# A change to a kernel

A Trainium2 kernel in raw Bass. Each change is traced through the code before it is run; then its result is given, and at the end why.

## The inputs

From the reference program:

~~~python
kernel_name = 'mk_conv_seq_d2_conv_nchw512_r2_c2f2f8'
_drawn_inputs = setup_inputs
def setup_inputs(seed: int=0):
    np.random.seed(seed)
    _w = jnp.asarray
    def _rec_inputs():
        import jax
        import jax.numpy as jnp
        _gk = jax.random.key(seed)
        x = -0.0002928 + 1 * jax.random.normal(jax.random.fold_in(_gk, 1), (8, 256, 32, 32), jnp.float32)
        return x
    x = _rec_inputs()
    def _L0_conv_setup():
        import jax, jax.numpy as jnp
        import numpy as np
        NUM_HEADS = 8
        NUM_GROUPS = 32
        EPS = 1e-05
        key = jax.random.key(seed)
        ks = jax.random.split(key, 7)
        B, C, Hs, Ws = (8, 256, 32, 32)
        x = jax.random.normal(ks[0], (B, C, Hs, Ws), jnp.float32)
        gn_w = 1.0 + 0.02 * jax.random.normal(ks[1], (C,), jnp.float32)
        gn_b = 0.02 * jax.random.normal(ks[2], (C,), jnp.float32)
        qkv_w = 0.02 * jax.random.normal(ks[3], (3 * C, C), jnp.float32)
        qkv_b = 0.02 * jax.random.normal(ks[4], (3 * C,), jnp.float32)
        proj_w = 0.02 * jax.random.normal(ks[5], (C, C), jnp.float32)
        proj_b = 0.02 * jax.random.normal(ks[6], (C,), jnp.float32)
        return {'x': x, 'gn_w': gn_w, 'gn_b': gn_b, 'qkv_w': qkv_w, 'qkv_b': qkv_b, 'proj_w': proj_w, 'proj_b': proj_b}
    _L0_conv_all = _L0_conv_setup()
    _L0_conv_in = {k: v for k, v in _L0_conv_all.items() if k in ('gn_w', 'gn_b', 'qkv_w', 'qkv_b', 'proj_w', 'proj_b')}
    del _L0_conv_all
    def _L1_conv_setup():
        import jax, jax.numpy as jnp
        import numpy as np
        key = jax.random.key(seed)
        k1, k2, k3, k4, k5 = jax.random.split(key, 5)
        B, C, H, W = (4, 256, 32, 32)
        Cq = C // 8
        x = jax.random.normal(k1, (B, C, H, W), dtype=jnp.float32)
        Wq = jax.random.normal(k2, (Cq, C), dtype=jnp.float32) * (1.0 / np.sqrt(C))
        Wk = jax.random.normal(k3, (Cq, C), dtype=jnp.float32) * (1.0 / np.sqrt(C))
        Wv = jax.random.normal(k4, (C, C), dtype=jnp.float32) * (1.0 / np.sqrt(C))
        gamma = jax.random.normal(k5, (1,), dtype=jnp.float32) * 0.1
        return {'x': x, 'Wq': Wq, 'Wk': Wk, 'Wv': Wv, 'gamma': gamma}
    _L1_conv_all = _L1_conv_setup()
    _L1_conv_in = {k: v for k, v in _L1_conv_all.items() if k in ('Wq', 'Wk', 'Wv', 'gamma')}
    del _L1_conv_all
    return {'x': x, 'L0_conv_gn_w': _L0_conv_in['gn_w'], 'L0_conv_gn_b': _L0_conv_in['gn_b'], 'L0_conv_qkv_w': _L0_conv_in['qkv_w'], 'L0_conv_qkv_b': _L0_conv_in['qkv_b'], 'L0_conv_proj_w': _L0_conv_in['proj_w'], 'L0_conv_proj_b': _L0_conv_in['proj_b'], 'L1_conv_Wq': _L1_conv_in['Wq'], 'L1_conv_Wk': _L1_conv_in['Wk'], 'L1_conv_Wv': _L1_conv_in['Wv'], 'L1_conv_gamma': _L1_conv_in['gamma']}
def setup_inputs(seed=0):
    import zlib
    import numpy as np
    out = dict(_drawn_inputs(seed))
    spreads = {}
    factors = {'L0_conv_gn_w': 8.0,
     'L0_conv_gn_b': 8.0,
     'L0_conv_qkv_w': 8.0,
     'L0_conv_qkv_b': 8.0,
     'L0_conv_proj_w': 7.49,
     'L0_conv_proj_b': 49.869}
    for name, (base, spread) in spreads.items():
        noise = np.random.default_rng([zlib.crc32(name.encode()), seed]).standard_normal(out[name].shape)
        drawn = base * np.exp(spread * noise) if base else spread * noise
        out[name] = jnp.asarray(drawn.astype(out[name].dtype))
    for name, factor in factors.items():
        out[name] = (out[name] * factor).astype(out[name].dtype)
    return out
~~~

## The kernel

This version passes the check below. Parts that the changes do not touch are left out, as marked.

~~~python
from contextlib import ExitStack
import concourse.bass as bass
from concourse import mybir
F32 = mybir.dt.float32
F32R = mybir.dt.float32r
I32 = mybir.dt.int32
ACT = mybir.ActivationFunctionType
ALU = mybir.AluOpType
AX = mybir.AxisListType
P = 128
B, C, T = 8, 256, 1024
KT = C // P
HEADS, CH = 8, 32
GROUPS = 2
GH = HEADS // GROUPS
HALF = T // 2
SB = T // P
QUARTER = T // 4
EPS = 1e-5
NEWTON = 3
SCALE = float(CH) ** -0.25
HI_HI_LO = 3 * CH
ROWS = HI_HI_LO + 2
L0_UNITS, L1_UNITS = 64, 8
SLOTS = L0_UNITS + L1_UNITS
STACK_DMAS = 6 * GH
PRING = 6
L1_AT = 48
PIECES, PIECES1 = 4, 2
PIECE = HALF // PIECES
def spread(plan, start, end, entries):
    for i, e in enumerate(entries):
        plan[start + i * (end - start) // len(entries)].append(e)
def max_entries(g, c):
    return [("M", g, c, j, tb, h) for j in range(GH) for tb in range(4) for h in range(2)] + [("MC", g, c), ("T", g, c)]
def plan_of(kind):
    plan = [[] for _ in range(SLOTS)]
    before, after = kind != "first", kind in ("first", "steady")
    chunk = {(g, c): max_entries(g, c) for g in range(GROUPS) for c in range(2)}
    maxima1 = [("M1", tb, h) for tb in range(SB) for h in range(2)] + [("MC1",), ("T1",)]
    qk = [[("QK", t, g, n) if n < 2 else ("HL", t, g) for t in range(2) for n in range(3)] for g in range(GROUPS)]
    early = 16
    def sums(g, c, at):
        plan[at].append(("SUM", g, c))
        for p in range(PIECES):
            plan[at + 1 + p].append(("R", g, c, p))
    def sums1():
        for c in range(4):
            at = L1_AT + 4 + 2 * c
            plan[at].append(("SUM1", c))
            for p in range(PIECES1):
                plan[at + 1 + p].append(("R1", c, p))
    if kind == "prologue":
        plan[0] = [("BN", 0), ("BN", 1), ("AGG",), ("G1",), ("G2",), ("NORM",), ("H", 0), ("H", 1)]
        plan[1] = qk[0]
        plan[2] = [e for e in qk[1] if e[0] == "QK"]
        plan[3] = chunk[0, 0] + [("HL", 0, 1), ("HL", 1, 1)]
# ... lines 58 to 71 left out
        spread(plan, 28, 29, [("VT1", 0)])
        spread(plan, 33, 47, [("VT1", q) for q in range(1, 4)])
    spread(plan, 3, 7, [("VT", 1, q) for q in range(2)])
    if after:
        for at, e in ((10, ("BN", 0)), (12, ("BN", 1)), (14, ("AGG",)), (15, ("G1",)), (16, ("G2",)), (17, ("NORM",)),
                      (19, ("H", 0)), (20, ("H", 1))):
            plan[at].append(e)
        spread(plan, 24, 36, [e for e in qk[0] if e[0] == "QK"])
        spread(plan, 34, 38, [("HL", t, 0) for t in range(2)])
        spread(plan, 58, 64, qk[1][:3])
        spread(plan, 64, 70, qk[1][3:])
        spread(plan, 42, 43, [("VT", 0, 0)])
        spread(plan, 57, 58, [("VT", 0, 1)])
    for ci, n in enumerate((14, 30, 46)):
        for pair in range(2):
            plan[n + 1 + pair].append(("A", ci, pair))
    sums(0, 0, 18)
    sums(0, 1, 35)
    sums(1, 0, 50)
    if before:
        sums1()
    spread(plan, 0, 9, chunk[0, 1][early:])
    spread(plan, 9, 27, chunk[1, 0])
    if before:
        spread(plan, 21, 43, maxima1)
    spread(plan, 27, 46, chunk[1, 1])
    if after:
        spread(plan, 46, 62, chunk[0, 0])
        spread(plan, 63, 72, chunk[0, 1][:early])
    return plan
NO_BANK = ("MC", "MC1", "BN", "AGG", "NORM", "H", "HL", "A", "R", "R1")
SCALAR_USES = ("QK", "VT", "VT1", "SUM", "SUM1")
def attention(nc, x, qkv_wT, qkv_b, gn_w, gn_b, proj_wT, proj_b, wqT, wkT, wvT, gamma, ident_in, gavg_in, out):
    x_v = x.rearrange("b (k p) t -> b p k t", p=P)
    out_v = out.rearrange("b (k p) t -> b p k t", p=P)
    kinds = ("prologue", "first", "steady", "last", "epilogue")
    plans = {k: plan_of(k) for k in kinds}
    banks = {k: [e for slot in plans[k] for e in slot if e[0] not in NO_BANK] for k in kinds}
    place = {k: {e: i for i, e in enumerate(banks[k])} for k in kinds}
    users = {"w": lambda e: True, "a": lambda e: e[0] in SCALAR_USES, "d": lambda e: e[0] not in SCALAR_USES}
    size = {u: {k: sum(map(of, banks[k])) for k in kinds} for u, of in users.items()}
    turn = {k: {e: sum(map(users["a" if e[0] in SCALAR_USES else "d"], banks[k][:i + 1]))
                for i, e in enumerate(banks[k])} for k in kinds}
    def w_base(kind, b, user="w"):
        n = size[user]
        if kind == "prologue":
            return 0
        if kind == "first":
            return n["prologue"]
        steady = n["prologue"] + n["first"] - n["steady"]
        if kind == "epilogue":
            return steady + n["steady"] * (B - 1) + n["last"]
        return n["steady"] * b + steady
    with ExitStack() as ctx:
        def sb(name, shape, dt=F32):
            return ctx.enter_context(nc.sbuf_tensor(name, shape, dt))
        def sem(name):
            return ctx.enter_context(nc.semaphore(name))
# ... lines 130 to 138 left out
        outb = sb("outb", [P, KT])
        gam = sb("gam", [P, 1])
        ident = sb("ident", [P, P])
        gavg = sb("gavg", [P, P])
        ones = sb("ones", [P, P])
        xa = sb("xa", [P, KT, T])
        h = sb("h", [P, KT, T])
        y = sb("y", [P, KT, T])
        part_hi = sb("part_hi", [P, 2, T], F32R)
        part_lo = sb("part_lo", [P, 2, T])
        qs = [sb(f"qs{g}", [P, GH, T], F32R) for g in range(GROUPS)]
        ks = [sb(f"ks{g}", [P, GH, T], F32R) for g in range(GROUPS)]
        qs1 = sb("l1_qs", [P, T], F32R)
        ks1 = sb("l1_ks", [P, T], F32R)
        vt = sb("vt", [P, SB, C])
        vt1 = sb("l1_vt", [P, SB, C])
        probs = sb("probs", [P, PRING, T])
        acc = sb("acc", [P, 2, 2, T])
        attn = sb("attn", [P, KT, T])
        raw1 = sb("raw1", [P, 4, KT, QUARTER])
        rec = sb("rec", [P, HALF])
        rec1 = sb("rec1", [P, 2, QUARTER])
        acc1 = acc[:, 1, 0, :]
        bst = sb("bst", [P, KT, 2, 6])
        mv = sb("mv", [P, KT, 2])
        mu = sb("mu", [P, KT])
        dev = sb("dev", [P, KT])
        dev2 = sb("dev2", [P, KT])
        vpd = sb("vpd", [P, KT])
        rstd = sb("rstd", [P, KT])
# ... lines 169 to 180 left out
        st = ctx.enter_context(nc.psum_tensor("st", [P, 2, T], F32))
        work = ctx.enter_context(nc.psum_tensor("work", [P, 3, HALF], F32))
        pv = ctx.enter_context(nc.psum_tensor("pv", [P, HALF], F32))
# ... lines 184 to 194 left out
        s_part = sem("s_part")
        s_scaled = sem("s_scaled")
        s_hi = sem("s_hi")
        s_hi1 = sem("s_hi1")
        s_stack = [sem(f"s_stack{g}") for g in range(GROUPS)]
# ... lines 200 to 202 left out
        s_mhi = [[sem(f"s_mhi{g}{c}") for c in range(2)] for g in range(GROUPS)]
        s_mrow = [[sem(f"s_mrow{g}{c}") for c in range(2)] for g in range(GROUPS)]
        s_mc1 = sem("s_mc1")
        s_mhi1 = sem("s_mhi1")
        s_mrow1 = sem("s_mrow1")
        s_st0 = sem("s_st0")
        s_st1 = sem("s_st1")
        s_exp0 = sem("s_exp0")
        s_exp1 = sem("s_exp1")
        s_pv0 = sem("s_pv0")
        s_pv1 = sem("s_pv1")
        s_copy0 = sem("s_copy0")
        s_copy1 = sem("s_copy1")
        s_add0 = sem("s_add0")
        s_addv = sem("s_addv")
        s_add1 = sem("s_add1")
        s_rec = sem("s_rec")
        s_norm = sem("s_norm")
        s_done1 = sem("s_done1")
        s_rec1 = sem("s_rec1")
        s_sc1 = sem("s_sc1")
        s_out = [sem(f"s_out{c}") for c in range(4)]
# ... lines 225 to 227 left out
        def wait_used(eng, e, kind, b):
            if e[0] in SCALAR_USES:
                eng.wait_ge(s_wa, w_base(kind, b, "a") + turn[kind][e])
            else:
                eng.wait_ge(s_wd, w_base(kind, b, "d") + turn[kind][e])
        def unit_use(n):
            if L1_AT <= n < L1_AT + L1_UNITS:
                return 1, n - L1_AT
            return 0, (n if n < L1_AT else n - L1_UNITS)
        def wait_unit_done(eng, sem0, sem1, n, b):
            layer, i = unit_use(n)
            if layer:
                eng.wait_ge(sem1, L1_UNITS * (b - 1) + i + 1)
            else:
                eng.wait_ge(sem0, L0_UNITS * b + i + 1)
        def wait_added(eng, i, b):
            ci, blk, pair = i // 16, i % 16 // 2, i % 2
            if blk == SB - 1:
                eng.wait_ge(s_addv, 8 * b + 2 * ci + pair + 1)
            else:
                eng.wait_ge(s_add0, ADDS0 * b + 12 * ci + 2 * (max(blk, 1) - 1) + pair + 1)
        def last_slot(ci):
            return 16 * ci + 15 + (L1_UNITS if ci >= L1_CHUNK else 0)
        def slots_of(kind):
            if kind == "prologue":
                return []
            if kind == "epilogue":
                return list(range(L1_AT, L1_AT + L1_UNITS))
            return [n for n in range(SLOTS) if kind != "first" or not L1_AT <= n < L1_AT + L1_UNITS]
        def stack_rows(eng, g, t, rows=(0, 1, 2), done=None):
            stack = (qs, ks)[t][g]
            hi, lo = part_hi[:, t, :].bitcast(F32), part_lo[:, t, :]
            for r in rows:
                src = ((hi, hi, lo) if t == 0 else (hi, lo, hi))[r]
                for j in range(GH):
                    eng.dma_start(stack[CH * r:CH * (r + 1), j, :].bitcast(F32),
                                  src[CH * j:CH * (j + 1), :]).then_inc(done or s_stack[g], 16)
        def run_steps(eng, step):
            step("prologue", -1)
            step("first", 0)
            with eng.Fori(1, B - 1) as b:
                step("steady", b)
            step("last", B - 1)
            step("epilogue", B)
        block = ctx.enter_context(nc.Block())
        @block.sync
        def _(sp):
            for k in range(KT):
                sp.dma_start(xa[:, k, :], x_v[0, :, k, :]).then_inc(s_x, 16)
            for dst, src in ((gavg[:, :], gavg_in), (gnw[:, :], gn_w), (gnb[:, :], gn_b), (qkvb[:, :], qkv_b)):
                sp.dma_start(dst, src).then_inc(s_norm_const, 16)
            for dst, src in ((wqkv[:, :, :], qkv_wT.rearrange("(k p) o -> p k o", p=P)),
                             (ident[:, :], ident_in),
# ... lines 281 to 284 left out
                             (projb[:, :], proj_b), (gam[:, :], gamma)):
                sp.dma_start(dst, src).then_inc(s_const, 16)
            for c in range(4):
                sp.sem_inc(s_out[c], 16)
            def max_rows(g, c, kind, b):
                wait_used(sp, ("T", g, c), kind, b)
                for part in range(2):
                    r = HI_HI_LO + part
                    for j in range(GH):
                        dst = qs[g][r:r + 1, j, c * HALF:(c + 1) * HALF].bitcast(F32).rearrange("o (t x) -> o t x", x=P)
                        sp.dma_start(dst, mrow[g][c][4 * j:4 * j + 4, part, :].bitcast(F32)).then_inc(s_mrow[g][c], 16)
            def step(kind, b):
                if kind == "prologue":
                    sp.wait_ge(s_hi, 1)
                    stack_rows(sp, 0, 0, (0,))
                    sp.wait_ge(s_part, 1)
                    stack_rows(sp, 0, 0, (2,))
                    sp.wait_ge(s_hi, 2)
                    stack_rows(sp, 0, 1, (0,))
                    sp.wait_ge(s_part, 2)
                    stack_rows(sp, 0, 1, (1,))
                    max_rows(0, 0, kind, b)
                    return
                if kind != "epilogue":
                    sp.wait_ge(s_wd, w_base(kind, b, "d"))
                    sp.wait_ge(s_part, 4 * b + 4)
                    for t in range(2):
                        stack_rows(sp, 1, t)
                if kind in ("first", "steady"):
                    sp.wait_ge(s_h, KT * (b + 1))
                    for k in range(KT):
                        sp.dma_start(xa[:, k, :], x_v[b + 1, :, k, :]).then_inc(s_x, 16)
                if kind == "first":
                    sp.dma_start(y[:, :, :], x_v[0]).then_inc(s_y, 16)
                if kind != "epilogue":
                    max_rows(0, 1, kind, b)
                if kind == "epilogue" or kind == "last" or kind == "steady":
                    wait_used(sp, ("QK1", 1), kind, b)
                    hi, lo = h[:, 0, :], h[:, 1, :]
                    for stack, p0, rows in ((qs1, 0, (hi, hi, lo)), (ks1, CH, (hi, lo, hi))):
                        for r, src in enumerate(rows):
                            sp.dma_start(stack[CH * r:CH * (r + 1), :].bitcast(F32), src[p0:p0 + CH, :]).then_inc(s_stack1, 16)
                if kind != "epilogue":
                    max_rows(1, 0, kind, b)
                if kind in ("first", "steady"):
                    sp.wait_ge(s_part, 4 * b + 6)
                    for t in range(2):
                        stack_rows(sp, 0, t)
                if kind != "first":
                    wait_used(sp, ("T1",), kind, b)
                    for part in range(2):
                        r = HI_HI_LO + part
                        dst = qs1[r:r + 1, :].bitcast(F32).rearrange("o (t x) -> o t x", x=P)
                        sp.dma_start(dst, mrow1[:, part, :].bitcast(F32)).then_inc(s_mrow1, 16)
                if kind != "epilogue":
                    max_rows(1, 1, kind, b)
                if kind != "first":
                    for c in range(4):
                        sp.wait_ge(s_done1, 4 * PIECES1 * (b - 1) + PIECES1 * (c + 1))
                        sp.dma_start(out_v[b - 1, :, :, c * QUARTER:(c + 1) * QUARTER],
                                     raw1[:, c, :, :]).then_inc(s_out[c], 16)
                if kind in ("steady", "last"):
                    sp.dma_start(y[:, :, :], x_v[b]).then_inc(s_y, 16)
                if kind in ("first", "steady"):
                    max_rows(0, 0, kind, b)
            run_steps(sp, step)
            for c in range(4):
                sp.wait_ge(s_out[c], 16 * (B + 1))
        @block.tensor
        def _(pe):
            mm = nc.tensor.matmul
            def scores_by_key(n, kind, b):
                layer, i = unit_use(n)
                if kind == "epilogue" and n < L1_AT + 2:
                    pe.wait_ge(s_exp0, L0_UNITS * B)
                elif n >= 2:
                    before = n - 2
                    if kind == "first" and L1_AT <= before < L1_AT + L1_UNITS:
                        before -= L1_UNITS
                    wait_unit_done(pe, s_exp0, s_exp1, before, b)
                elif kind != "first":
                    pe.wait_ge(s_exp0, L0_UNITS * b - 1 + n)
                if layer:
                    c, part = i // 2, i % 2
# ... lines 369 to 383 left out
            def product_l0(n, b):
                _, i = unit_use(n)
                g, blk = i // 32, i % 16 // 2
                wait_unit_done(pe, s_exp0, s_exp1, n, b)
                for j in range(GH):
                    last = mm(pv[CH * j:CH * (j + 1), :], vt[:, blk, g * P + CH * j:g * P + CH * (j + 1)],
                              probs[:, (n - 1 + j // 2) % PRING, (j % 2) * HALF:(j % 2 + 1) * HALF],
                              start=(blk == 0), stop=(blk == SB - 1), tile_position=(0, CH * j))
                last.then_inc(s_pv0, 1)
            def pv_free(ci, kind, b):
                if ci == L1_CHUNK and kind != "first":
                    pe.wait_ge(s_copy1, 4 * b)
                elif ci > 0 or kind != "first":
                    pe.wait_ge(s_copy0, 4 * b + ci)
            def product_l1(n, kind, b, between):
                _, i = unit_use(n)
                wait_unit_done(pe, s_exp0, s_exp1, n, b)
                if i == 0:
                    pe.wait_ge(s_copy0, 4 * B if kind == "epilogue" else 4 * b + L1_CHUNK)
                elif i % 2 == 0:
                    pe.wait_ge(s_copy1, 4 * (b - 1) + i // 2)
                for q in range(4):
                    for m in range(KT):
                        last = mm(pv[:, m * QUARTER:(m + 1) * QUARTER], vt1[:, 4 * (i % 2) + q, m * P:(m + 1) * P],
                                  probs[:, n % PRING, q * QUARTER:(q + 1) * QUARTER],
                                  start=(i % 2 == 0 and q == 0 and m == 0), stop=(i % 2 == 1 and q == 3),
                                  skip_group_check=True)
                    if q == 3:
                        last.then_inc(s_pv1, 1)
                    for e in between[q::4]:
                        fill_bank(e, kind, b)
            def fill_bank(e, kind, b):
                i = place[kind][e]
                if i >= 3:
                    wait_used(pe, banks[kind][i - 3], kind, b)
                elif kind != "prologue" and i == 0:
# ... lines 420 to 423 left out
                if what == "M":
                    _, g, c, j, tb, half = e
                    if (j, tb, half) == (0, 0, 0) and c == 0:
                        pe.wait_ge(s_stack[g], 16 * STACK_DMAS * (b + (2 if g == 0 else 1)))
                    t0 = c * HALF + tb * P
                    last = mm(bank, qs[g][0:HI_HI_LO, j, t0:t0 + P], ks[g][0:HI_HI_LO, j, half * HALF:(half + 1) * HALF],
# ... lines 430 to 436 left out
                elif what == "T":
                    _, g, c = e
                    pe.wait_ge(s_mc[g][c], b + (2 if (g, c) == (0, 0) else 1))
                    last = nc.tensor.transpose(bank[0:16, 0:P], mcol[:, :], ident[:, :])
                elif what == "T1":
# ... lines 442 to 505 left out
            def step(kind, b):
                units = slots_of(kind)
                for n, entries in enumerate(plans[kind]):
                    entries = [e for e in entries if e[0] not in NO_BANK]
                    if n in units:
                        scores_by_key(n, kind, b)
                    if L1_AT + 2 <= n < L1_AT + 2 + L1_UNITS and n - 2 in units:
                        if n == L1_AT + 2:
                            wait_used(pe, ("VT1", 3), kind, b)
                        product_l1(n - 2, kind, b, entries)
                        continue
                    for e in entries:
                        fill_bank(e, kind, b)
                    if n == 1 and kind not in ("prologue", "first"):
                        product_l0(SLOTS - 1, b - 1)
                    elif n % 2 and n - 3 in units and unit_use(n - 2)[0] == 0:
                        ci = unit_use(n - 2)[1] // 16
                        if unit_use(n - 2)[1] % 16 == 1:
                            pv_free(ci, kind, b)
                            if ci == 2:
                                wait_used(pe, ("VT", 1, 1), kind, b)
                            elif ci == 0 and kind == "first":
                                wait_used(pe, ("VT", 0, 1), "prologue", b - 1)
                        product_l0(n - 2, b)
            run_steps(pe, step)
        @block.scalar
        def _(act):
            def exponentials(n, kind, b):
                layer, i = unit_use(n)
                if layer:
                    act.wait_ge(s_st1, L1_UNITS * (b - 1) + i + 1)
                else:
                    act.wait_ge(s_st0, L0_UNITS * b + i + 1)
                prev = n - PRING
                if kind == "first" and L1_AT <= prev < L1_AT + L1_UNITS:
                    prev -= -(-(prev - L1_AT + 1) // PRING) * PRING
                if kind == "epilogue" and n < L1_AT + PRING:
                    act.wait_ge(s_pv0, 32 * B)
                    act.wait_ge(s_addv, 8 * B)
                elif prev >= 0:
                    pl, pi = unit_use(prev)
                    if pl:
                        act.wait_ge(s_pv1, L1_UNITS * (b - 1) + pi + 1)
                        act.wait_ge(s_add1, ADDS1 * (b - 1) + 3 * (pi // 2) + 1)
                    else:
                        act.wait_ge(s_pv0, 32 * b + pi // 2 + 1)
                        wait_added(act, pi, b)
                elif kind != "first":
                    act.wait_ge(s_pv0, 32 * b + 1 + prev // 2)
                    wait_added(act, L0_UNITS + prev, b - 1)
                nc.scalar.activation(probs[:, n % PRING, :], st[:, n % 2, :], ACT.Exp).then_inc(s_exp1 if layer else s_exp0, 1)
            def use_bank(e, kind, b):
                i = place[kind][e]
                bank = work[:, i % 3, :]
                if e[0] == "QK" and e[3] == 0:
                    if kind == "prologue" and e == ("QK", 0, 0, 0):
                        act.wait_ge(s_scaled, 1)
                    if e[2] == 1 and kind == "prologue":
                        pass
                    elif e[1] == 0 and e[2] == 1:
                        act.wait_ge(s_stack[0], 16 * STACK_DMAS * (b + 2))
                    elif e[1] == 0 and kind != "prologue":
                        act.wait_ge(s_stack[1], 16 * STACK_DMAS * (b + 1))
                elif e == ("VT", 1, 0) and kind != "first":
                    act.wait_ge(s_pv0, 32 * b)
                elif e[0] == "SUM":
                    n = (4 * (b - 1) if e[1:] == (1, 1) else 4 * b) + 2 * e[1] + e[2]
                    if kind != "first" or e[1:] != (0, 0):
                        act.wait_ge(s_norm, PIECES * n)
                elif e[0] == "SUM1":
                    if e[1] >= 2:
                        act.wait_ge(s_done1, PIECES1 * (4 * (b - 1) + e[1] - 1))
                act.wait_ge(s_w, w_base(kind, b) + i + 1)
                if e[0] == "SUM":
                    last = nc.scalar.copy(rec[:, :], bank)
                elif e[0] == "SUM1":
                    last = nc.scalar.copy(rec1[:, e[1] % 2, :], bank[:, 0:QUARTER])
                elif e[0] == "QK":
                    _, t, g, n = e
                    dst = attn if kind == "prologue" and g == 1 else part_lo
                    last = nc.scalar.activation(dst[:, t, n * HALF:(n + 1) * HALF], bank, ACT.Identity,
                                                bias=qkbs[:, 2 * t + g:2 * t + g + 1], scale=SCALE)
                elif e[0] == "VT":
                    _, g, q = e
                    last = nc.scalar.copy(vt[:, 4 * q:4 * q + 4, g * P:(g + 1) * P], bank.rearrange("p (s c) -> p s c", s=4))
                else:
                    last = nc.scalar.copy(vt1[:, 2 * e[1]:2 * e[1] + 2, :], bank.rearrange("p (s c) -> p s c", s=2))
                last.then_inc(s_wa, 1)
            def step(kind, b):
                units = slots_of(kind)
                for n, entries in enumerate(plans[kind]):
                    if n in units:
                        exponentials(n, kind, b)
                    for e in entries:
                        if e[0] in SCALAR_USES:
                            use_bank(e, kind, b)
                        elif e[0] == "H":
                            act.wait_ge(s_stats, 6 * (b + 2))
                            if e[1] == 0 and kind != "prologue":
                                act.wait_ge(s_w, w_base(kind, b) + place[kind][("VT", 1, 1)] + 1)
                                if kind != "first":
                                    act.wait_ge(s_stack1, 96 * b)
                            nc.scalar.activation(h[:, e[1], :], xa[:, e[1], :], ACT.Identity, bias=aff_b[:, e[1]:e[1] + 1],
                                                 scale=aff_a[:, e[1]:e[1] + 1]).then_inc(s_h, 1)
                    if kind == "prologue":
                        continue
                    if L1_AT + 2 <= n < L1_AT + 2 + L1_UNITS and n % 2 and n - 2 in units:
                        c = (n - L1_AT - 3) // 2
                        act.wait_ge(s_pv1, L1_UNITS * (b - 1) + 2 * c + 2)
                        act.wait_ge(s_out[c], 16 * b)
                        nc.scalar.copy(raw1[:, c, :, :], pv[:, :].rearrange("p (m t) -> p m t", m=KT)).then_inc(s_copy1, 1)
                    ci = 3 if n == 1 and kind != "first" else {last_slot(c) + 2: c for c in range(3)}.get(n, -1)
                    if ci >= 0 and (kind != "epilogue" or ci == 3):
                        bb = b - 1 if ci == 3 else b
                        act.wait_ge(s_pv0, 32 * bb + 8 * (ci + 1))
                        if ci == 0 and kind != "first":
                            act.wait_ge(s_w, w_base(kind, b) + place[kind][("P", KT - 1, 1)] + 1)
                        nc.scalar.copy(attn[:, ci // 2, (ci % 2) * HALF:(ci % 2 + 1) * HALF], pv[:, :]).then_inc(s_copy0, 1)
            run_steps(act, step)
        @block.gpsimd
        def _(pool):
# ... lines 627 to 630 left out
            def step(kind, b):
                if kind == "prologue":
                    for t, r in ((0, 1), (1, 2)):
                        pool.wait_ge(s_hi, t + 1)
                        stack_rows(pool, 0, t, (r,), s_soft)
                    pool.wait_ge(s_soft, 16 * 2 * GH)
                    pool.sem_inc(s_stack[0], 16 * 2 * GH)
                    return
                base = w_base(kind, b)
                for n in slots_of(kind):
                    layer, i = unit_use(n)
                    if layer:
                        c = i // 2
                        if i % 2 == 0:
                            continue
                        pool.wait_ge(s_exp1, L1_UNITS * (b - 1) + i + 1)
                        if c:
                            pool.wait_ge(s_w, base + place[kind][("SUM1", c - 1)] + 1)
                        a0 = ADDS1 * (b - 1) + 3 * c
                        pool.tensor_tensor(acc1, probs[:, (n - 1) % PRING, :], probs[:, n % PRING, :],
                                           ALU.add).then_inc(s_add1, 1)
                        pool.wait_ge(s_add1, a0 + 1)
                        pool.tensor_tensor(acc1[:, 0:HALF], acc1[:, 0:HALF], acc1[:, HALF:T], ALU.add).then_inc(s_add1, 1)
                        pool.wait_ge(s_add1, a0 + 2)
                        pool.tensor_tensor(acc1[:, 0:QUARTER], acc1[:, 0:QUARTER], acc1[:, QUARTER:HALF],
                                           ALU.add).then_inc(s_add1, 1)
                        continue
                    ci, blk, pair = i // 16, i % 16 // 2, i % 2
                    if blk in (0, SB - 1):
                        continue
                    pool.wait_ge(s_exp0, L0_UNITS * b + i + 1)
                    if blk == 1 and pair == 0:
                        if ci == 0 and kind != "first":
                            pool.wait_ge(s_w, base)
                        elif ci == 1 and kind != "first":
                            pool.wait_ge(s_w, base + place[kind][("SUM", 1, 1)] + 1)
                        elif ci == 3 and kind != "first":
                            pool.wait_ge(s_w, base + place[kind][("SUM1", 3)] + 1)
                        elif ci >= 2:
                            pool.wait_ge(s_w, base + place[kind][("SUM", 0, ci - 2)] + 1)
                    a = acc[:, ci % 2, pair, :]
                    if blk > 1:
                        wait_added(pool, i - 2, b)
                    first = probs[:, (n - 2) % PRING, :] if blk == 1 else a
                    pool.tensor_tensor(a, first, probs[:, n % PRING, :], ALU.add).then_inc(s_add0, 1)
            run_steps(pool, step)
        @block.vector
        def _(dve):
            def use_bank(e, kind, b):
                base = w_base(kind, b)
                i = place[kind][e]
                if e[0] == "M" and e[3:] == (0, 0, 0):
                    g, c = e[1:3]
                    if g == c == 0 and kind != "prologue":
                        dve.wait_ge(s_mc[1][1], b + 1)
                    elif (g, c) == (0, 1):
                        dve.wait_ge(s_mc[0][0], b + 2)
                    elif g:
                        dve.wait_ge(s_mc[g - 1 + c][1 - c], b + 1)
                dve.wait_ge(s_w, base + i + 1)
                bank = work[:, i % 3, :]
                what = e[0]
                if what == "M":
                    _, g, c, j, tb, half = e
                    last = dve.reduce_max(mpart[:, 4 * j + tb, half:half + 1], bank, AX.X)
                elif what == "M1":
                    _, tb, half = e
                    last = dve.reduce_max(mpart1[:, tb, half:half + 1], bank, AX.X)
                elif what in ("T", "T1"):
                    if what == "T":
                        _, g, c = e
                        ahead = 1 if (g, c) == (0, 0) else 0
                        rows, src, done, hi_done, n = (mrow[g][c], bank[0:16, 0:P], s_mrow[g][c], s_mhi[g][c], b + ahead)
                        if kind not in ("prologue", "first") or (kind == "first" and ahead):
                            dve.wait_ge(done, 128 * n)
                    else:
                        rows, src, hi_done, n = mrow1, bank[0:SB, 0:P], s_mhi1, b - 1
                    dve.tensor_scalar(rows[:, 0, :], src, -1.0, None, ALU.mult).then_inc(hi_done, 1)
                    dve.wait_ge(hi_done, n + 1)
                    last = dve.scalar_tensor_tensor(rows[:, 1, :], src, -1.0, rows[:, 0, :].bitcast(F32),
                                                    ALU.mult, ALU.subtract)
                elif what == "P":
                    _, m, n = e
                    if (m, n) == (0, 0):
                        dve.wait_ge(s_y, 16 * b)
                    yy = y[:, m, n * HALF:(n + 1) * HALF]
                    last = dve.scalar_tensor_tensor(yy, bank, outb[:, m:m + 1], yy, ALU.add, ALU.add)
                elif what == "QK1":
                    n = e[1]
                    src = bank[0:2 * CH, :]
                    hi = h[0:2 * CH, 0, n * HALF:(n + 1) * HALF]
                    dve.tensor_copy(hi.bitcast(F32R), src).then_inc(s_hi1, 1)
                    dve.wait_ge(s_hi1, 2 * (b - 1) + n + 1)
                    last = dve.tensor_tensor(h[0:2 * CH, 1, n * HALF:(n + 1) * HALF].bitcast(F32R), src, hi, ALU.subtract)
                elif what == "PB":
                    dve.wait_ge(s_const, 16 * 8)
                    last = dve.tensor_tensor(outb[:, :], bank[:, 0:KT], projb[:, :], ALU.add)
                elif what == "G1":
                    n = 6 * (b + 1)
                    dve.tensor_copy(mu[:, :], bank[:, 0:KT])
                    dve.tensor_tensor(dev[:, :], mv[:, :, 0], bank[:, 0:KT], ALU.subtract).then_inc(s_stats, 1)
                    dve.wait_ge(s_stats, n + 2)
                    dve.tensor_tensor(dev2[:, :], dev[:, :], dev[:, :], ALU.mult).then_inc(s_stats, 1)
                    dve.wait_ge(s_stats, n + 3)
                    last = dve.tensor_tensor(vpd[:, :], dev2[:, :], mv[:, :, 1], ALU.add)
                elif what == "G2":
                    last = dve.tensor_scalar(var[:, :], bank[:, 0:KT], EPS, None, ALU.add)
                last.then_inc(s_wd, 1)
            def normalize(kind, b):
# ... lines 740 to 758 left out
                dve.wait_ge(s_stats, n + 5)
                dve.tensor_tensor(aff_b[:, :], gnb[:, :], mua[:, :], ALU.subtract).then_inc(s_stats, 1)
                dve.wait_ge(s_stats, n + 6)
            def own_step(e, kind, b):
                if e[0] == "HL":
                    _, t, g = e
                    k = 4 * (b + 1) + 2 * g + t
                    wait_used(dve, ("QK", t, g, 1), kind, b)
                    if g == 0 and kind != "prologue":
                        dve.wait_ge(s_st0, L0_UNITS * b + 32)
                    src = part_lo
                    if kind == "prologue" and g == 1:
                        src = attn
                        dve.wait_ge(s_stack[0], 16 * STACK_DMAS)
                    dve.tensor_copy(part_hi[:, t, :], src[:, t, :]).then_inc(s_hi, 1)
                    dve.wait_ge(s_hi, k + 1)
                    dve.tensor_tensor(part_lo[:, t, :].bitcast(F32R), src[:, t, :], part_hi[:, t, :].bitcast(F32),
                                      ALU.subtract).then_inc(s_part, 1)
                elif e[0] == "R":
                    _, g, c, p = e
                    n = (4 * (b - 1) if (g, c) == (1, 1) else 4 * b) + 2 * g + c
                    if p == 0:
                        wait_used(dve, ("SUM", g, c), kind, b)
                        dve.wait_ge(s_copy0, n + 1)
                    r = rec[:, p * PIECE:(p + 1) * PIECE]
                    dve.reciprocal(r, r).then_inc(s_rec, 1)
                    dve.wait_ge(s_rec, PIECES * n + p + 1)
                    a = attn[:, g, c * HALF + p * PIECE:c * HALF + (p + 1) * PIECE]
                    dve.tensor_tensor(a, a, r, ALU.mult).then_inc(s_norm, 1)
                elif e[0] == "R1":
                    _, c, p = e
                    n = PIECES1 * (4 * (b - 1) + c) + p
                    if p == 0:
                        wait_used(dve, ("SUM1", c), kind, b)
                        dve.wait_ge(s_copy1, 4 * (b - 1) + c + 1)
                    r = rec1[:, c % 2, p * PIECE:(p + 1) * PIECE]
# ... lines 795 to 816 left out
                elif e[0] == "A":
                    _, ci, pair = e
                    bb = b - 1 if ci == 3 else b
                    i = 16 * ci + 14 + pair
                    dve.wait_ge(s_exp0, L0_UNITS * bb + i + 1)
                    wait_added(dve, i - 2, bb)
                    n = last_slot(ci) - 1 + pair
                    a = acc[:, ci % 2, pair, :]
                    dve.tensor_tensor(a, a, probs[:, n % PRING, :], ALU.add).then_inc(s_addv, 1)
                elif e[0] == "MC":
                    _, g, c = e
                    wait_used(dve, ("M", g, c, GH - 1, 3, 1), kind, b)
                    dve.tensor_tensor(mcol[:, :], mpart[:, :, 0], mpart[:, :, 1], ALU.max).then_inc(s_mc[g][c], 1)
                else:
                    wait_used(dve, ("M1", SB - 1, 1), kind, b)
                    dve.tensor_tensor(mcol1[:, :], mpart1[:, :, 0], mpart1[:, :, 1], ALU.max).then_inc(s_mc1, 1)
            def step(kind, b):
                for entries in plans[kind]:
                    for e in entries:
                        if e[0] == "H":
                            continue
                        if e[0] in NO_BANK:
                            own_step(e, kind, b)
                        elif e[0] not in SCALAR_USES:
                            use_bank(e, kind, b)
# ... lines 842 to 845 left out
def kernel(x, L0_conv_gn_w, L0_conv_gn_b, L0_conv_qkv_w, L0_conv_qkv_b, L0_conv_proj_w, L0_conv_proj_b,
# ... lines 847 to 850 left out
    def columns(v):
        return np.ascontiguousarray(np.asarray(v).reshape(-1, P).T)
    def parts_first(w):
        w = np.asarray(w)
        return np.swapaxes(w.reshape(HEADS, 3, CH, -1), 0, 1).reshape(3 * C, -1)
# ... lines 856 to 873 left out
    args = [nc.dram_tensor(f"in_{k}", a.shape, mybir.dt.from_np(a.dtype), kind="ExternalInput").ap()
            for k, a in arrays.items()]
    out = nc.dram_tensor("out_0", (B, C, T), F32, kind="ExternalOutput").ap()
# ... lines 877 to 880 left out
~~~

## The check

Each version is built for the chip and then run in the instruction-level simulator with its race detector on. The run must end, and the outputs must be finite and agree with the reference within bounds. A version can fail by a data race, a semaphore race, a deadlock, NaN or inf, wrong values, a read of memory that it has not written, or a refusal by the build. The simulator fills memory that was never written with NaN and refuses most reads of bytes that still belong to an earlier tile.

## Change 1, to the kernel above

~~~diff
--- before.py
+++ after.py
@@ -24,7 +24,7 @@
 L0_UNITS, L1_UNITS = 64, 8
 SLOTS = L0_UNITS + L1_UNITS
 STACK_DMAS = 6 * GH
-PRING = 6
+PRING = 4
 L1_AT = 48
 PIECES, PIECES1 = 4, 2
 PIECE = HALF // PIECES
@@ -45,6 +45,8 @@
         for p in range(PIECES):
             plan[at + 1 + p].append(("R", g, c, p))
     def sums1():
+        for i in range(L1_UNITS):
+            plan[L1_AT + i + 1].append(("LO", i))
         for c in range(4):
             at = L1_AT + 4 + 2 * c
             plan[at].append(("SUM1", c))
@@ -99,8 +101,8 @@
         spread(plan, 46, 62, chunk[0, 0])
         spread(plan, 63, 72, chunk[0, 1][:early])
     return plan
-NO_BANK = ("MC", "MC1", "BN", "AGG", "NORM", "H", "HL", "A", "R", "R1")
-SCALAR_USES = ("QK", "VT", "VT1", "SUM", "SUM1")
+NO_BANK = ("MC", "MC1", "BN", "AGG", "NORM", "H", "HL", "A", "LO", "R", "R1")
+SCALAR_USES = ("QK", "VT", "SUM", "SUM1")
 def attention(nc, x, qkv_wT, qkv_b, gn_w, gn_b, proj_wT, proj_b, wqT, wkT, wvT, gamma, ident_in, gavg_in, out):
     x_v = x.rearrange("b (k p) t -> b p k t", p=P)
     out_v = out.rearrange("b (k p) t -> b p k t", p=P)
@@ -145,17 +147,19 @@
         h = sb("h", [P, KT, T])
         y = sb("y", [P, KT, T])
         part_hi = sb("part_hi", [P, 2, T], F32R)
-        part_lo = sb("part_lo", [P, 2, T])
+        part_lo = sb("part_lo", [P, 2, T], F32R)
         qs = [sb(f"qs{g}", [P, GH, T], F32R) for g in range(GROUPS)]
         ks = [sb(f"ks{g}", [P, GH, T], F32R) for g in range(GROUPS)]
         qs1 = sb("l1_qs", [P, T], F32R)
         ks1 = sb("l1_ks", [P, T], F32R)
         vt = sb("vt", [P, SB, C])
-        vt1 = sb("l1_vt", [P, SB, C])
+        vt1 = sb("l1_vt", [P, SB, C], F32R)
+        vt1_lo = sb("l1_vt_lo", [P, SB, C], F32R)
         probs = sb("probs", [P, PRING, T])
         acc = sb("acc", [P, 2, 2, T])
         attn = sb("attn", [P, KT, T])
         raw1 = sb("raw1", [P, 4, KT, QUARTER])
+        whole = raw1[:, :, :, :].rearrange("p c m t -> p (c m t)").rearrange("p (t x) -> p t x", x=T)
         rec = sb("rec", [P, HALF])
         rec1 = sb("rec1", [P, 2, QUARTER])
         acc1 = acc[:, 1, 0, :]
@@ -209,6 +213,9 @@
         s_st1 = sem("s_st1")
         s_exp0 = sem("s_exp0")
         s_exp1 = sem("s_exp1")
+        s_phi1 = sem("s_l1_phi")
+        s_plo1 = sem("s_l1_plo")
+        s_vhi1 = sem("s_l1_vhi")
         s_pv0 = sem("s_pv0")
         s_pv1 = sem("s_pv1")
         s_copy0 = sem("s_copy0")
@@ -256,7 +263,7 @@
             return [n for n in range(SLOTS) if kind != "first" or not L1_AT <= n < L1_AT + L1_UNITS]
         def stack_rows(eng, g, t, rows=(0, 1, 2), done=None):
             stack = (qs, ks)[t][g]
-            hi, lo = part_hi[:, t, :].bitcast(F32), part_lo[:, t, :]
+            hi, lo = part_hi[:, t, :].bitcast(F32), part_lo[:, t, :].bitcast(F32)
             for r in rows:
                 src = ((hi, hi, lo) if t == 0 else (hi, lo, hi))[r]
                 for j in range(GH):
@@ -397,17 +404,19 @@
                     pe.wait_ge(s_copy0, 4 * b + ci)
             def product_l1(n, kind, b, between):
                 _, i = unit_use(n)
-                wait_unit_done(pe, s_exp0, s_exp1, n, b)
+                pe.wait_ge(s_plo1, L1_UNITS * (b - 1) + i + 1)
                 if i == 0:
                     pe.wait_ge(s_copy0, 4 * B if kind == "epilogue" else 4 * b + L1_CHUNK)
                 elif i % 2 == 0:
                     pe.wait_ge(s_copy1, 4 * (b - 1) + i // 2)
                 for q in range(4):
                     for m in range(KT):
-                        last = mm(pv[:, m * QUARTER:(m + 1) * QUARTER], vt1[:, 4 * (i % 2) + q, m * P:(m + 1) * P],
-                                  probs[:, n % PRING, q * QUARTER:(q + 1) * QUARTER],
-                                  start=(i % 2 == 0 and q == 0 and m == 0), stop=(i % 2 == 1 and q == 3),
-                                  skip_group_check=True)
+                        v_hi, v_lo = (v[:, 4 * (i % 2) + q, m * P:(m + 1) * P] for v in (vt1, vt1_lo))
+                        p_hi, p_lo = (p[:, i % 2, q * QUARTER:(q + 1) * QUARTER] for p in (part_hi, part_lo))
+                        for k, (v, p) in enumerate(((v_hi, p_hi), (v_hi, p_lo), (v_lo, p_hi))):
+                            last = mm(pv[:, m * QUARTER:(m + 1) * QUARTER], v, p,
+                                      start=(i % 2 == 0 and q == 0 and m == 0 and k == 0),
+                                      stop=(i % 2 == 1 and q == 3 and k == 2), skip_group_check=True)
                     if q == 3:
                         last.then_inc(s_pv1, 1)
                     for e in between[q::4]:
@@ -545,7 +554,7 @@
                 elif prev >= 0:
                     pl, pi = unit_use(prev)
                     if pl:
-                        act.wait_ge(s_pv1, L1_UNITS * (b - 1) + pi + 1)
+                        act.wait_ge(s_plo1, L1_UNITS * (b - 1) + pi + 1)
                         act.wait_ge(s_add1, ADDS1 * (b - 1) + 3 * (pi // 2) + 1)
                     else:
                         act.wait_ge(s_pv0, 32 * b + pi // 2 + 1)
@@ -554,18 +563,28 @@
                     act.wait_ge(s_pv0, 32 * b + 1 + prev // 2)
                     wait_added(act, L0_UNITS + prev, b - 1)
                 nc.scalar.activation(probs[:, n % PRING, :], st[:, n % 2, :], ACT.Exp).then_inc(s_exp1 if layer else s_exp0, 1)
+                if layer:
+                    if i < 2:
+                        if kind == "steady":
+                            act.wait_ge(s_stack[0], 16 * STACK_DMAS * (b + 2))
+                        elif kind == "last":
+                            act.wait_ge(s_stack[1], 16 * STACK_DMAS * (b + 1))
+                    else:
+                        act.wait_ge(s_pv1, L1_UNITS * (b - 1) + i - 1)
+                    act.wait_ge(s_exp1, L1_UNITS * (b - 1) + i + 1)
+                    nc.scalar.copy(part_hi[:, i % 2, :], probs[:, n % PRING, :]).then_inc(s_phi1, 1)
             def use_bank(e, kind, b):
                 i = place[kind][e]
                 bank = work[:, i % 3, :]
                 if e[0] == "QK" and e[3] == 0:
-                    if kind == "prologue" and e == ("QK", 0, 0, 0):
+                    _, t, g, _ = e
+                    if kind == "prologue" and (t, g) == (0, 0):
                         act.wait_ge(s_scaled, 1)
-                    if e[2] == 1 and kind == "prologue":
-                        pass
-                    elif e[1] == 0 and e[2] == 1:
-                        act.wait_ge(s_stack[0], 16 * STACK_DMAS * (b + 2))
-                    elif e[1] == 0 and kind != "prologue":
-                        act.wait_ge(s_stack[1], 16 * STACK_DMAS * (b + 1))
+                    if g == 1 or kind != "prologue":
+                        act.wait_ge(s_part, 4 * (b + 1) + 2 * g + t - 1)
+                    if kind == "steady" and (t, g) == (0, 1):
+                        for c in range(4):
+                            act.wait_ge(s_out[c], 16 * (b + 1))
                 elif e == ("VT", 1, 0) and kind != "first":
                     act.wait_ge(s_pv0, 32 * b)
                 elif e[0] == "SUM":
@@ -582,14 +601,15 @@
                     last = nc.scalar.copy(rec1[:, e[1] % 2, :], bank[:, 0:QUARTER])
                 elif e[0] == "QK":
                     _, t, g, n = e
-                    dst = attn if kind == "prologue" and g == 1 else part_lo
-                    last = nc.scalar.activation(dst[:, t, n * HALF:(n + 1) * HALF], bank, ACT.Identity,
+                    last = nc.scalar.activation(whole[:, t, n * HALF:(n + 1) * HALF], bank, ACT.Identity,
                                                 bias=qkbs[:, 2 * t + g:2 * t + g + 1], scale=SCALE)
                 elif e[0] == "VT":
                     _, g, q = e
                     last = nc.scalar.copy(vt[:, 4 * q:4 * q + 4, g * P:(g + 1) * P], bank.rearrange("p (s c) -> p s c", s=4))
                 else:
-                    last = nc.scalar.copy(vt1[:, 2 * e[1]:2 * e[1] + 2, :], bank.rearrange("p (s c) -> p s c", s=2))
+                    nc.scalar.copy(vt1[:, 2 * e[1]:2 * e[1] + 2, :],
+                                   bank.rearrange("p (s c) -> p s c", s=2)).then_inc(s_vhi1, 1)
+                    return
                 last.then_inc(s_wa, 1)
             def step(kind, b):
                 units = slots_of(kind)
@@ -597,7 +617,7 @@
                     if n in units:
                         exponentials(n, kind, b)
                     for e in entries:
-                        if e[0] in SCALAR_USES:
+                        if e[0] in SCALAR_USES or e[0] == "VT1":
                             use_bank(e, kind, b)
                         elif e[0] == "H":
                             act.wait_ge(s_stats, 6 * (b + 2))
@@ -612,6 +632,8 @@
                     if L1_AT + 2 <= n < L1_AT + 2 + L1_UNITS and n % 2 and n - 2 in units:
                         c = (n - L1_AT - 3) // 2
                         act.wait_ge(s_pv1, L1_UNITS * (b - 1) + 2 * c + 2)
+                        if c == 0 and kind == "steady":
+                            act.wait_ge(s_part, 4 * b + 6)
                         act.wait_ge(s_out[c], 16 * b)
                         nc.scalar.copy(raw1[:, c, :, :], pv[:, :].rearrange("p (m t) -> p m t", m=KT)).then_inc(s_copy1, 1)
                     ci = 3 if n == 1 and kind != "first" else {last_slot(c) + 2: c for c in range(3)}.get(n, -1)
@@ -722,6 +744,11 @@
                     dve.tensor_copy(hi.bitcast(F32R), src).then_inc(s_hi1, 1)
                     dve.wait_ge(s_hi1, 2 * (b - 1) + n + 1)
                     last = dve.tensor_tensor(h[0:2 * CH, 1, n * HALF:(n + 1) * HALF].bitcast(F32R), src, hi, ALU.subtract)
+                elif what == "VT1":
+                    q = e[1]
+                    dve.wait_ge(s_vhi1, 4 * (b - 1) + q + 1)
+                    last = dve.tensor_tensor(vt1_lo[:, 2 * q:2 * q + 2, :], bank.rearrange("p (s c) -> p s c", s=2),
+                                             vt1[:, 2 * q:2 * q + 2, :].bitcast(F32), ALU.subtract)
                 elif what == "PB":
                     dve.wait_ge(s_const, 16 * 8)
                     last = dve.tensor_tensor(outb[:, :], bank[:, 0:KT], projb[:, :], ALU.add)
@@ -766,14 +793,21 @@
                     wait_used(dve, ("QK", t, g, 1), kind, b)
                     if g == 0 and kind != "prologue":
                         dve.wait_ge(s_st0, L0_UNITS * b + 32)
-                    src = part_lo
-                    if kind == "prologue" and g == 1:
-                        src = attn
-                        dve.wait_ge(s_stack[0], 16 * STACK_DMAS)
-                    dve.tensor_copy(part_hi[:, t, :], src[:, t, :]).then_inc(s_hi, 1)
+                    if g == 1:
+                        dve.wait_ge(s_stack[0], 16 * STACK_DMAS * (b + 2))
+                        if kind == "steady":
+                            dve.wait_ge(s_pv1, L1_UNITS * b)
+                    elif kind != "prologue":
+                        dve.wait_ge(s_stack[1], 16 * STACK_DMAS * (b + 1))
+                    dve.tensor_copy(part_hi[:, t, :], whole[:, t, :]).then_inc(s_hi, 1)
                     dve.wait_ge(s_hi, k + 1)
-                    dve.tensor_tensor(part_lo[:, t, :].bitcast(F32R), src[:, t, :], part_hi[:, t, :].bitcast(F32),
+                    dve.tensor_tensor(part_lo[:, t, :], whole[:, t, :], part_hi[:, t, :].bitcast(F32),
                                       ALU.subtract).then_inc(s_part, 1)
+                elif e[0] == "LO":
+                    i = e[1]
+                    dve.wait_ge(s_phi1, L1_UNITS * (b - 1) + i + 1)
+                    dve.tensor_tensor(part_lo[:, i % 2, :], probs[:, (L1_AT + i) % PRING, :],
+                                      part_hi[:, i % 2, :].bitcast(F32), ALU.subtract).then_inc(s_plo1, 1)
                 elif e[0] == "R":
                     _, g, c, p = e
                     n = (4 * (b - 1) if (g, c) == (1, 1) else 4 * b) + 2 * g + c
~~~

### Trace

1. The diff, hunk by hunk.
- `PRING` 6→4: `probs` is `[P, 4, T]`, and every `% PRING` changes.
- `sums1` adds `("LO", i)` at slots 49..56. `NO_BANK` gains `LO`.
- `SCALAR_USES` loses `VT1`, so it counts on `s_wd`.
- `part_lo` and `vt1` become F32R. `vt1_lo` is new, and `whole` is a view of all of `raw1` as `[P, 2, T]`.
- New semaphores are `s_phi1`, `s_plo1`, `s_vhi1`.
- `stack_rows` bitcasts `part_lo`.
- `product_l1` waits `s_plo1` and runs three matmuls per (q, m) on `part_hi`/`part_lo`.
- `exponentials`: the ring wait for layer 1 goes to `s_plo1`, and a copy into `part_hi` is added.
- Scalar `use_bank`: QK writes `whole`, with waits on `s_part` and `s_out`. VT1 increments `s_vhi1`.
- The `raw1` copy gains `act.wait_ge(s_part, 4 * b + 6)`.
- Vector: a VT1 subtract, new HL waits reading `whole`, and LO.

2. Space. `probs` loses 2·1024·4 = 8192 bytes per partition. `vt1_lo` adds 8·256·4 = 8192. The net is zero, and `whole` allocates nothing.

3. Ring of four. 72 is a multiple of 4, so slot numbers stay aligned across steps.
- In "first", n=56 has prev 52, reduced by 2·4 to 44, the true last user of ring place 0. n=59 goes from 55 to 47.
- In a steady step, n=0 has prev −4 and waits `s_pv0` 32b−1, which is the pair of slots 68 and 69.
- n=18 waits the A entry for slot 14, which the vector queue meets in plan 15; n=19 waits the one in plan 16. PE's own `s_exp0` wait for exp 18 comes at slot 20, and no cycle appears there.
- The placement of A for chunk 3 is in left-out lines of `plan_of`.

4. Layer-1 halves of the probabilities. Unit i copies to `part_hi[:, i % 2]` after `s_exp1` reaches its own count and, for i≥2, after `s_pv1` reaches 8(b−1)+i−1, meaning product i−2 has ended. LO(i) waits `s_phi1` 8(b−1)+i+1, so it also follows product i−2 before rewriting `part_lo`. The product waits `s_plo1`. Ring reuse at n=52 waits `s_plo1` for unit 0, and the `s_add1` wait covers Pool. Each read is covered by a wait.

5. Can the copy's `s_pv1` wait lock against fills interleaved in `product_l1`? ACT at slot 48+i waits product i−2, which PE runs at the same slot. At slot 50 the shown entries are SUM first, then about two M entries. A fill waits on the entry three places earlier, so the third entry depends only on an earlier slot. A fourth entry falls in `between[3::4]`, after the `s_pv1` increment. No cycle arises among the shown entries.

6. VT1. ACT copies the bank into `vt1` and increments `s_vhi1`; the vector queue waits 4(b−1)+q+1 before reading the same bank and `vt1`. The two engines' PSUM reads are therefore ordered, which matters because the Trainium skill's PSUM page says that even two reads of one bank and quadrant by different engines collide. `last.then_inc(s_wd, 1)` then releases the bank, and `wait_used` for VT1 now looks at `s_wd`. This agrees.

7. `whole` in the prologue and "first".
- Prologue group 1 waits `s_part` 2+t−1: 1 for t=0, 2 for t=1, the HL of group 0.
- In "first" (b=0), QK(0,0) waits 3 and QK(1,0) waits 4, both from the prologue's group 1. QK(0,1) waits 5 and QK(1,1) waits 6, from the group-0 HLs at slots 34 and 36. `raw1` has no layer-1 use yet. HL itself waits the stack DMAs before rewriting `part_hi`.

8. `whole` in "steady", b=1. Group 0 is written from slot 24 after `s_part` 7 and 8, and read by HL at 34 and 36. The `raw1` copy at slot 51 waits `s_part` 10, so it does not overwrite unread bytes. The next writer of `whole` is group 1. Its guard is

`if kind == "steady" and (t, g) == (0, 1):` `act.wait_ge(s_out[c], 16 * (b + 1))` for all four c.

The initial `sp.sem_inc(s_out[c], 16)` gives 16. The "first" step stores no output, since the store sits under `if kind != "first"`. At b=1 the need is 32, so the wait asks for the output DMAs of this very step, c=3 included.

9. Where does that wait stand in the ACT order? `spread(plan, 58, 64, qk[1][:3])` puts its three entries at 58+0, 58+2 and 58+4. `qk[1][0]` is `("QK", 0, 1, 0)`, so it lands in slot 58. `sums1` uses `at = L1_AT + 4 + 2 * c`, which for c=3 is 48+4+6 = 58, so `("SUM1", 3)` also lands in slot 58. The `if after:` block runs before `if before: sums1()`, so the QK is appended first. ACT walks `for e in entries` and meets QK(0,0-half) of group 1 before SUM1(3).

10. What produces `s_out[3]`? SP executes `sp.wait_ge(s_done1, 4 * PIECES1 * (b - 1) + PIECES1 * (c + 1))`; for b=1, c=3 that is 8. The increments of `s_done1` are in left-out lines, but the shown R1 numbering, two pieces per c, and the SUM1 wait on it point to R1. The entries `("R1", 3, 0)` and `("R1", 3, 1)` sit at slots 59 and 60. The first begins `wait_used(dve, ("SUM1", c), kind, b)`, a wait on `s_wa` up to the turn of SUM1(3). Only ACT advances `s_wa`, and its turn follows the QK's in `banks`.

11. Could anything break the ring? ACT stands at `s_out[3] >= 32`. The vector queue cannot pass R1(3,0), because `s_wa` lacks both the QK and the SUM1(3) increments. SP cannot issue the c=3 store. `rec1` for c=3 is filled only by that SUM1(3) copy on ACT, behind the wait. c=0..2 do finish: their SUM1 entries are at 52, 54 and 56. The skill's PSUM page states ScalarE's queue is strict FIFO, so SUM1(3) cannot overtake. Before the change the QK at this place waited on `s_stack[0]`, not on the layer-1 output, so the cycle is new.

12. Remaining places. HL of group 1 waits `s_pv1` 8b, reached by product 7 at PE slot 57, which closes. "last" and "epilogue" hold no QK and are not reached.

13. Forecast. The prologue and "first" appear ordered, and the shown data accesses of steady b=1 are covered by waits up to slot 58. There ACT waits for the store of the fourth quarter, whose scaling needs a SUM1 copy queued behind that wait. This holds on every schedule, so a deadlock in the first steady step is expected. The unseen `s_done1` increment lines are the only remaining doubt.

Verdict before the run: it deadlocks (chance of passing: 3 in 100).

### Result

The version deadlocked.

~~~text
DeadlockException: Deadlock detected!
simulate(): machine quiescent with 9 timeline(s) still parked — deadlock:
  Core 0: ACT waits for SP, SP waits for DVE, DVE waits for PE, PE waits for ACT.
  The program has branches, so an instruction said to be still to come may never run.
  Core 0: ACT is stuck at I-5267 (RegisterAlu, just before kernel.py:604): s_out3 (Sem156) is 16 and must be >= 32. SP I-353 (DMACopy, kernel.py:351) would add 16, but comes 1 instruction after I-8986, where SP is stuck; 2 more instructions would add to it.
  Core 0: SP is stuck at I-8986 (FusedRegOps, just before kernel.py:351): s_done1 (Sem150) is 6 and must be >= 8. DVE I-8108 (TensorTensor, kernel.py:836) adds 1 on each pass of its loop, and DVE is stuck in that loop at I-8249; 23 more instructions would add to it.
  Core 0: DVE is stuck at I-8249 (TensorReduce, kernel.py:717): s_w (Sem108) is 367 and must be >= 368. PE I-1357 (Matmult, kernel.py:438) adds 1 on each pass of its loop, and PE is stuck in that loop at I-2770; 332 more instructions would add to it.
  Core 0: PE is stuck at I-2770 (Matmult, kernel.py:438): s_wa (Sem110) is 40 and must be >= 41. ACT I-4611 (TensorCopy, kernel.py:599) adds 1 on each pass of its loop, and ACT is stuck in that loop at I-5267; 34 more instructions would add to it.
  Core 0: P
~~~

## Trying a fix

Steps 8 to 11 found it: ACT parks with `s_out3` 16 below 32, SP with `s_done1` 6 below 8, behind `("SUM1", 3)`. The message is cut after its PE line. Each QK half needs only its own quarter stored, so the wait belongs per half.

~~~diff
--- before.py
+++ after.py
@@ -583,7 +583,4 @@
                     if g == 1 or kind != "prologue":
                         act.wait_ge(s_part, 4 * (b + 1) + 2 * g + t - 1)
-                    if kind == "steady" and (t, g) == (0, 1):
-                        for c in range(4):
-                            act.wait_ge(s_out[c], 16 * (b + 1))
                 elif e == ("VT", 1, 0) and kind != "first":
                     act.wait_ge(s_pv0, 32 * b)
@@ -602,4 +599,6 @@
                 elif e[0] == "QK":
                     _, t, g, n = e
+                    if kind == "steady" and g == 1:
+                        act.wait_ge(s_out[2 * t + n], 16 * (b + 1))
                     last = nc.scalar.activation(whole[:, t, n * HALF:(n + 1) * HALF], bank, ACT.Identity,
                                                 bias=qkbs[:, 2 * t + g:2 * t + g + 1], scale=SCALE)
~~~

A quarter holds `KT * QUARTER` = 512 elements, exactly one `HALF`, so `whole[:, t]` half n is quarter 2t+n. The QKs at 58, 60, 64 and 66 then need R1 pieces ending at 54, 56, 58 and 60, whose SUM1 copies precede them on ACT. No space or count changes. The remaining risk is a later fault in steady, "last" or "epilogue", partly in left-out lines; their shown waits appear consistent. Chance of passing: 86 in 100.

The patched version passed the check.

The run confirms the patched waits in the simulator; the patched version was not run on a chip. The patch cures the fault: in a steady step each group-1 write of half of `whole` still waits for the store of the quarter it overwrites, and no part of the change is given up. The original `e[3] == 0` block could also hold the cure, with quarters 0 and 1 awaited for t=0 and 2 and 3 for t=1, since SUM1(3) in slot 58 stands before the t=1 QK in slot 64; that form was not run.

## Why change 1 failed

The deciding rule is the one that step 11 cites from the Trainium skill's PSUM page: ScalarE's queue is strict FIFO, so SUM1(3) cannot pass a wait that stands before it. Before the change this QK wrote `part_lo`, which no output store reads, so no such wait was needed. A chip would hang as well, since no increment can ever come; this was not run.

The trace in hindsight. Steps 8 to 11 decided it: the wait for all four quarters, the shared slot, the order of the two appends, and the store that needs the later copy.

Step 11 names R1(3, 0) as the place the vector queue cannot pass. The message shows that queue parked sooner, at an M reduce. The shown bank users in slot 58 are QK, SUM1 and two M; the second M reuses the bank of the QK, so PE waits there. The R1 dependency stands behind it and alone would also close the cycle.

Step 10 rested on left-out lines for the `s_done1` increments; the message places them on a DVE TensorTensor, as assumed. Step 3 left the chunk-3 A entries open; the patched version passes with the same ring of four, which settles that for this check.

To carry over. When a scratch buffer is moved onto an output staging buffer and its writer gains a wait for the output stores, check that every instruction those stores need can run before that wait: what the writer's own engine supplies must stand earlier in its program, entry order inside a shared slot included. The write needs to wait only for the stores whose bytes it replaces; a wait for more is harmless to correctness only where it closes no cycle.
